# A change to a kernel

A Trainium2 kernel in raw Bass. Each change is traced through the code before it is run; then its result is given, and at the end why.

## The inputs

From the reference program:

~~~python
kernel_name = 'mk_flamingo_gated_d4_seqx_r8_bd17b5'
~~~

The reference program's inputs, by name, type and shape:

~~~text
x: float32 [32, 128, 128]
ctx_1024: float32 [32, 77, 128]
mask_BxSxS2_if1: int32 [32, 128, 77]
g_xattn: float32 [4]
g_ffn: float32 [4]
L0_xattn_W: float32 [128, 256]
L0_xattn_b: float32 [128]
L0_ffn_w_gate: float32 [384, 128]
L0_ffn_w_up: float32 [384, 128]
L0_ffn_w_down: float32 [128, 384]
L1_xattn_in_proj_weight: float32 [384, 128]
L1_xattn_in_proj_bias: float32 [384]
L1_xattn_out_w: float32 [128, 128]
L1_xattn_out_b: float32 [128]
L1_ffn_Wp: float32 [128, 128]
L1_ffn_sim_matrix: float32 [8, 128]
L1_ffn_temperature: float32 []
L1_ffn_W1: float32 [8, 128, 512]
L1_ffn_b1: float32 [8, 512]
L1_ffn_W2: float32 [8, 512, 128]
L1_ffn_b2: float32 [8, 128]
L2_xattn_Wq: float32 [128, 128]
L2_xattn_Wkv: float32 [128, 256]
L2_xattn_Wproj: float32 [128, 128]
L2_xattn_q_gamma: float32 [8]
L2_xattn_k_gamma: float32 [8]
L2_ffn_W1: float32 [128, 512]
L2_ffn_b1: float32 [512]
L2_ffn_quantum_phases: float32 [512]
L2_ffn_quantum_weights_real: float32 [512]
L2_ffn_quantum_weights_imag: float32 [512]
L2_ffn_W2: float32 [512, 128]
L2_ffn_b2: float32 [128]
L3_xattn_Wq: float32 [128, 128]
L3_xattn_Wk: float32 [128, 128]
L3_xattn_Wv: float32 [128, 128]
L3_xattn_Wo: float32 [128, 128]
L3_xattn_bo: float32 [128]
L3_ffn_gate_w: float32 [16, 128]
L3_ffn_Wg: float32 [16, 512, 128]
L3_ffn_Wu: float32 [16, 512, 128]
L3_ffn_Wd: float32 [16, 128, 512]
L3_ffn_Sg: float32 [256, 128]
L3_ffn_Su: float32 [256, 128]
L3_ffn_Sd: float32 [128, 256]
~~~

## The kernel

This version passes the check below. Parts that the changes do not touch are left out, as marked.

~~~python
from contextlib import ExitStack
import concourse.bass as bass
from concourse import mybir
F32 = mybir.dt.float32
BF16 = mybir.dt.bfloat16
I32 = mybir.dt.int32
ALU = mybir.AluOpType
ACT = mybir.ActivationFunctionType
X = mybir.AxisListType.X
RMAX = bass.bass_isa.ReduceOp.max
P = 128
D = 128
NT = 32
KEYS = 77
HEADS = 16
HD = D // HEADS
GROUPS = 4
HG = HEADS // GROUPS
NTOK = NT * P
BLK = 512
NBLK = NTOK // BLK
TB = BLK // P
MAGIC = 12582912.0
# ... lines 24 to 29 left out
class Sems:
    def __init__(self, nc, ctx, stage):
        self.nc, self.stage, self.made = nc, stage, []
        ctx.callback(self.clear)
    def one(self, name):
        self.made.append(self.nc.alloc_semaphore(f"{self.stage}_{name}"))
        return self.made[-1]
    def two(self, name):
        return [self.one(f"{name}{p}") for p in range(2)]
# ... lines 39 to 41 left out
class Chain:
    def __init__(self, eng, sem):
        self.eng, self.sem, self.n = eng, sem, 0
    def __call__(self, ins):
        ins.then_inc(self.sem, 1)
        self.n += 1
        self.eng.wait_ge(self.sem, self.n)
def constants(nc, t, d):
    with ExitStack() as ctx:
# ... lines 51 to 54 left out
        block = ctx.enter_context(nc.Block())
        @block.sync
        def _(sp):
            sp.dma_start(t["x"][:], d["x"]).then_inc(loads, 16)
            sp.dma_start(t["ctxT"][:], d["ctxT"]).then_inc(loads, 16)
            sp.dma_start(t["graw"][:, 0:4], d["g_xattn"].partition_broadcast(P)).then_inc(loads, 16)
            sp.dma_start(t["graw"][:, 4:8], d["g_ffn"].partition_broadcast(P)).then_inc(loads, 16)
            sp.wait_ge(loads, 64)
        @block.gpsimd
        def _(pool):
# ... lines 65 to 71 left out
            step(pool.affine_select(out=t["headmask"][:], in_=t["headmask"][:], compare_op=ALU.is_ge, fill=0.0,
                                    base=0, pattern=[[-HD, HEADS]], channel_multiplier=1))
            step(pool.affine_select(out=t["headmask"][:], in_=t["headmask"][:], compare_op=ALU.is_ge, fill=0.0,
                                    base=HD - 1, pattern=[[HD, HEADS]], channel_multiplier=-1))
# ... lines 76 to 81 left out
            step(pool.memset(t["minus_half"][:], -0.5))
            step(pool.memset(t["plus_half"][:], 0.5))
# ... lines 84 to 89 stand in the diff
            sc.activation(t["gate"][:], t["graw"][:], ACT.Tanh).then_inc(gates, 1)
def layernorm(nc, t, stage, row_any=None):
    with ExitStack() as ctx:
        s = Sems(nc, ctx, stage)
        steps, centred, squared, var_ready, rstd_ready, scaled, turned, kept = (
            s.one("steps"), s.one("centred"), s.one("squared"), s.one("var_ready"), s.one("rstd_ready"),
            s.two("scaled"), s.two("turned"), s.two("kept"))
        ps = t["ps"]
        small = t["small"]
        mean, var, rstd = small[:, 0:NT], small[:, NT:2 * NT], small[:, 2 * NT:3 * NT]
        x3 = t["x"][:].rearrange("p (n d) -> p n d", d=D)
        xc3 = t["xc"][:].rearrange("p (n d) -> p n d", d=D)
        wide = lambda a: a.unsqueeze(2).broadcast_to([P, NT, D])
        block = ctx.enter_context(nc.Block())
# ... lines 104 to 124 left out
        def _(pool):
            pool.wait_ge(var_ready, 1)
            pool.tensor_tensor(rstd, var, t["minus_half"][:, 0:NT], ALU.pow).then_inc(rstd_ready, 1)
        @block.tensor
        def _(pe):
            with pe.Fori(0, NBLK // 2) as j:
                for p in range(2):
                    pe.wait_ge(scaled[p], j + 1)
                    pe.wait_ge(kept[p], j)
                    for i in range(TB):
                        ins = pe.transpose(ps[:, p, i * P:i * P + P], t["stage"][p][:, i * P:i * P + P], t["ident"][:])
                    ins.then_inc(turned[p], 1)
        @block.scalar
        def _(sc):
            sc.wait_ge(centred, 1)
            sc.activation(t["xnT"][:], t["xc"][:], ACT.Square).then_inc(squared, 1)
            sc.wait_ge(rstd_ready, 1)
            with sc.Fori(0, NBLK // 2) as j:
                for p in range(2):
                    sc.wait_ge(turned[p], j + 1)
                    sc.activation(t["xnT"][:, bass.ds((2 * j + p) * BLK, BLK)], ps[:, p, :], ACT.Copy).then_inc(kept[p], 1)
# ... lines 146 to 150 left out
        ps = t["ps"]
        w = t["wstat"]
        block = ctx.enter_context(nc.Block())
        @block.sync
        def _(sp):
            sp.dma_start(w[:, 0:256], d["l0_WT"]).then_inc(loads, 16)
            sp.dma_start(t["row"][:, 0:D], d["l0_b"]).then_inc(loads, 16)
# ... lines 158 to 165 left out
                    v.tensor_scalar(t["stage"][p][:, 0:P], t["small"][:, bass.ds(2 * j + p, 1)].broadcast_to([P, P]),
                                    1.0 / KEYS, None, ALU.mult).then_inc(mean_ready[p], 1)
                    v.tensor_copy(t["stage"][p][:, P:2 * P], t["xnT"][:, bass.ds((2 * j + p) * P, P)]).then_inc(feat[p], 1)
# ... lines 169 to 171 left out
                    v.scalar_tensor_tensor(xb, ps[:, p, 0:D], t["gate"][:, 0:1], xb, ALU.mult, ALU.add).then_inc(residual[p], 1)
# ... lines 173 to 186 left out
        came, read, steps = s.two("came"), s.two("read"), s.one("steps")
        block = ctx.enter_context(nc.Block())
        n = 8
        @block.sync
        def _(sp):
            for c in range(NT // n):
                if c >= 2:
                    sp.wait_ge(read[c % 2], c // 2)
                sp.dma_start(t["maski"][c % 2][:], d["mask"][:, c * n * KEYS:(c + 1) * n * KEYS]).then_inc(came[c % 2], 16)
        @block.vector
        def _(v):
            step = Chain(v, steps)
            for c in range(NT // n):
                v.wait_ge(came[c % 2], 16 * (c // 2 + 1))
                nz = t["maskf"][:, 0:n * KEYS]
                v.tensor_scalar(nz, t["maski"][c % 2][:], 0.0, None, ALU.not_equal).then_inc(read[c % 2], 1)
                v.wait_ge(read[c % 2], c // 2 + 1)
                step(v.tensor_reduce(t["row_any"][:, c * n:c * n + n], nz.rearrange("p (n k) -> p n k", k=KEYS), X, ALU.max))
# ... lines 205 to 209 left out
        loads, made, squared, means, rooted, inverted, normed = (
            s.one("loads"), s.one("made"), s.one("squared"), s.one("means"), s.one("rooted"), s.one("inverted"), s.one("normed"))
        ps, w = t["ps"], t["wstat"]
# ... lines 213 to 215 left out
        block = ctx.enter_context(nc.Block())
        @block.sync
        def _(sp):
            sp.dma_start(w[:, 0:256], d[f"{layer}_W"][:, 0:256]).then_inc(loads, 16)
            sp.dma_start(t["cols"][:, 0:2], d[f"{layer}_gamma"]).then_inc(loads, 16)
# ... lines 221 to 230 left out
        def _(sc):
            for src, dst, wt, gamma, n, blocks, before in parts:
                with sc.Fori(0, blocks) as j:
                    sc.wait_ge(made, before + j + 1)
                    sc.activation(sq[:, 0:n], ps[:, 0, 0:n], ACT.Square).then_inc(squared, 1)
                    sc.wait_ge(means, before + j + 1)
                    sc.activation(root[:, 0:n], ps[:, 1, 0:n], ACT.Sqrt, bias=t["eps"][:]).then_inc(rooted, 1)
# ... lines 238 to 247 left out
def attention(nc, t, d, layer, gate_at, bias_qk=False, bias_v=False, bias_out=False, ready_qk=False, masked=False):
    with ExitStack() as ctx:
# ... lines 250 to 261 left out
        ps = t["ps"]
        w = t["wstat"]
        VB = ps[0:KEYS, 1, 128:128 + D]
# ... lines 265 to 270 left out
        def at(n):
            return n // 2, n % 2
        def run(eng, project, score, weigh, output=None):
# ... lines 274 to 292 left out
        block = ctx.enter_context(nc.Block())
# ... lines 294 to 322 left out
                pool.tensor_copy(t["stage"][p][:, 0:KEYS], tile_cols(t["ctxT"], j, p, KEYS)).then_inc(ctx_staged[p], 1)
# ... lines 324 to 455 left out
                v.scalar_tensor_tensor(xb, OUT, t["gate"][:, gate_at:gate_at + 1], xb, ALU.mult, ALU.add).then_inc(residual[p], 1)
# ... lines 457 to 461 left out
    C = 3
# ... lines 463 to 468 left out
        loads, steps, own_max, all_max, wq_ready, w_turned, w_kept, x_ready = (
            s.one("loads"), s.one("steps"), s.one("own_max"), s.one("all_max"), s.one("wq_ready"), s.one("w_turned"),
            s.one("w_kept"), s.one("x_ready"))
# ... lines 472 to 474 left out
        down_made, down_kept, turned, residual = s.two("down_made"), s.two("down_kept"), s.two("turned"), s.two("residual")
        ps = t["ps"]
        def sb(name, shape):
            return ctx.enter_context(nc.sbuf_tensor("l0f_" + name, shape, F32))
        up, gate = sb("up", [P, C * NTOK]), sb("gate", [P, C * NTOK])
# ... lines 480 to 484 left out
        block = ctx.enter_context(nc.Block())
        @block.sync
        def _(sp):
            sp.dma_start(wraw[:], d["l0f_W"]).then_inc(loads, 16)
# ... lines 489 to 543 left out
                    v.scalar_tensor_tensor(xb, ps[:, 2 + p, :], t["gate"][:, gate_at:gate_at + 1], xb, ALU.mult, ALU.add).then_inc(residual[p], 1)
        @block.gpsimd
        def _(pool):
            for k in range(5):
                pool.wait_ge(own_max, {0: 1, 1: 3, 2: 3, 3: 4, 4: 5}[k])
                pool.partition_all_reduce(qs[:, 4 * k + 1:4 * k + 2], qs[:, 4 * k:4 * k + 1], P, RMAX).then_inc(all_max, 1)
# ... lines 550 to 600 left out
def experts(nc, t, d, stage, E, C, kind, gate_at=None, weight=None, bias1=False, bias2=False):
    nin = 2 if kind == "glu" else 1
    width = (nin + 1) * C * P + (C if bias1 else 0)
    NQ = 2 if E > 1 else 1
    with ExitStack() as ctx:
        s = Sems(nc, ctx, stage)
        came, used = [s.one(f"came{q}") for q in range(NQ)], [s.one(f"used{q}") for q in range(NQ)]
        made, acted, h_step = s.two("made"), s.two("acted"), s.two("h_step")
        h_ready, down_made, residual = s.two("h_ready"), s.two("down_made"), s.two("residual")
        ps = t["ps"]
        def sb(name, shape):
            return ctx.enter_context(nc.sbuf_tensor(f"{stage}_sb_{name}", shape, F32))
        wb = [sb(f"w{q}", [P, width]) for q in range(NQ)]
        b2 = [sb(f"b2{q}", [1, D]) for q in range(NQ)]
        spare = sb("spare", [1, 1])
        h = [sb(f"h{p}", [P, C, BLK]) for p in range(2)]
        ga = [sb(f"ga{p}", [P, BLK]) for p in range(2)]
        sn = [sb(f"sn{p}", [P, BLK]) for p in range(2)] if kind == "sine" else None
        block = ctx.enter_context(nc.Block())
        n_in = 16 * (1 + bias2)
        def chunk_free(eng, p, m, c):
            if c >= 2:
                eng.wait_ge(h_ready[p], m * C + c - 1)
            elif p == 1:
                eng.wait_ge(h_ready[0], m * C + C - 1 + c)
            else:
                eng.wait_ge(h_ready[1], m * C)
# ... lines 628 to 642 left out
        def loops(eng, each, end=None):
# ... lines 644 to 655 left out
        HB = C // 2
# ... lines 657 to 709 left out
        def _(v):
            def end(q):
                v.memset(spare[:], 0.0).then_inc(used[q], 1)
            def each(k, q, e, j):
# ... lines 714 to 729 left out
                for p in range(2):
# ... lines 731 to 735 left out
                        v.scalar_tensor_tensor(xb, ps[:, 4 + p, :], t["gate"][:, gate_at:gate_at + 1], xb, ALU.mult, ALU.add).then_inc(residual[p], 1)
                    else:
                        for i in range(TB):
                            at = (2 * j + p) * TB + i
                            xb = t["x"][:, bass.ds(at * P, P)]
                            ins = v.scalar_tensor_tensor(xb, ps[:, 4 + p, i * P:(i + 1) * P], weight[:, bass.ds(e * NT + at, 1)], xb, ALU.mult, ALU.add)
                        ins.then_inc(residual[p], 1)
            loops(v, each, end)
def route_scores(nc, t, d, stage, E, norm):
    with ExitStack() as ctx:
        s = Sems(nc, ctx, stage + "r")
# ... lines 747 to 753 stand in the diff
        raw = ctx.enter_context(nc.sbuf_tensor(stage + "_route_raw", [P, NT, M], F32))
        sqs = [ctx.enter_context(nc.sbuf_tensor(f"{stage}_route_sq{p}", [P, BLK], F32)) for p in range(2)]
        vec = ctx.enter_context(nc.sbuf_tensor(stage + "_route_vec", [E, P], F32))
# ... lines 757 to 760 left out
        block = ctx.enter_context(nc.Block())
        @block.sync
        def _(sp):
            if norm:
                sp.dma_start(w[:, 0:128], d[f"{stage}_proj"]).then_inc(loads, 16)
                sp.dma_start(vec[:], d[f"{stage}_vec"]).then_inc(loads, 16)
                sp.dma_start(temp[:, 0:1], d[f"{stage}_temp"].partition_broadcast(P)).then_inc(loads, 16)
            else:
                sp.dma_start(G, d[f"{stage}_G"]).then_inc(loads, 16)
# ... lines 770 to 794 left out
        def _(sc):
            with sc.Fori(0, NBLK // 2) as j:
                for p in range(2):
# ... lines 798 to 802 left out
                    sc.wait_ge(made[p], j)
                    sc.activation(t["stage"][p][:], src, ACT.Copy).then_inc(kept[p], 1)
                    if norm:
# ... lines 806 to 811 stand in the diff
                pool.wait_ge(sums_ready, 1)
                pool.tensor_tensor(norms, norms, t["plus_half"][:], ALU.pow).then_inc(norms_ready, 1)
# ... lines 814 to 839 left out
                v.tensor_tensor(t["scores"][:, :, 0:E], raw[:, :, 0:E], norms.unsqueeze(2).broadcast_to([P, NT, E]), ALU.mult)
            else:
                v.tensor_copy(t["scores"][:, :, 0:E], raw[:, :, 0:E])
def top_two(nc, t, E, gate_at):
    with ExitStack() as ctx:
        s = Sems(nc, ctx, "top2")
# ... lines 846 to 852 stand in the diff
        block = ctx.enter_context(nc.Block())
        @block.gpsimd
        def _(pool):
            pool.iota(rank[:], pattern=[[0, NT], [-1, E]], base=E, channel_multiplier=0, allow_small_or_imprecise_dtypes=True).then_inc(rank_ready, 1)
        @block.vector
        def _(v):
# ... lines 859 to 869 left out
            v.tensor_tensor(p2[:], v2[:], v1[:], ALU.subtract).then_inc(shifted, 1)
            v.wait_ge(exp_ready, 1)
            step(v.tensor_scalar(p1[:], p2[:], 1.0, None, ALU.add))
# ... lines 873 to 881 stand in the diff
            sc.activation(p2[:], p2[:], ACT.Exp).then_inc(exp_ready, 1)
def top_tokens(nc, t, E, K, gate_at):
    BITS = 30
    with ExitStack() as ctx:
# ... lines 886 to 897 stand in the diff
        count, enough = sb("count", [P, E]), sb("enough", [P, E])
        ps = t["ps"]
        raw = t["scores"][:, :, 0:E]
        by_tile = lambda a: a[:].rearrange("p e n -> p n e")
        over_e = lambda a: a[:].unsqueeze(2).broadcast_to([P, NT, E])
        over_n = lambda a: a.unsqueeze(2).broadcast_to([P, E, NT])
        block = ctx.enter_context(nc.Block())
# ... lines 905 to 915 stand in the diff
        def _(sc):
            sc.wait_ge(shifted, 1)
            sc.activation(score[:], score[:], ACT.Exp).then_inc(exp_ready, 1)
        @block.tensor
        def _(pe):
            with pe.Fori(0, BITS) as j:
                pe.wait_ge(counted, j + 1)
                pe.matmul(ps[:, 0, 0:E], t["ones"][:], count[:], start=True, stop=True).then_inc(summed, 1)
            pe.wait_ge(counted, BITS + 1)
            pe.matmul(ps[:, 0, 0:E], t["ones"][:], count[:], start=True, stop=True).then_inc(summed, 1)
            flat = work[:].rearrange("p e n -> p (e n)")
            pe.wait_ge(counted, BITS + 2)
            pe.matmul(ps[:, 1, :], tri[:], flat, start=True, stop=True).then_inc(summed, 1)
            pe.matmul(ps[:, 2, :], t["ones"][:], flat, start=True, stop=True).then_inc(summed, 1)
        @block.vector
        def _(v):
            step = Chain(v, steps)
            step(v.tensor_reduce(top[:], raw, X, ALU.max))
            v.tensor_tensor(by_tile(score), raw, over_e(top), ALU.subtract).then_inc(shifted, 1)
            v.wait_ge(exp_ready, 1)
# ... lines 936 to 942 stand in the diff
                    v.wait_ge(loop_steps, j * LOOP + n)
                did(v.tensor_copy(biti[:], bit[:]), 1)
                did(v.tensor_tensor(cand[:], thr[:], biti[:].broadcast_to([P, E]), ALU.bitwise_or), 2)
                did(v.tensor_tensor(work[:], score[:], over_n(cand[:].bitcast(F32)), ALU.is_ge), 3)
                v.tensor_reduce(count[:], work[:], X, ALU.add).then_inc(counted, 1)
# ... lines 948 to 956 left out
            v.tensor_tensor(work[:], score[:], limit, ALU.is_equal).then_inc(counted, 1)
# ... lines 958 to 960 left out
            flat = lambda a: a[:].rearrange("p e n -> p (e n)")
            step(v.tensor_tensor_scan(flat(before), flat(reset), ps[:, 2, :], 0.0, ALU.mult, ALU.add))
            step(v.tensor_tensor(flat(before), flat(before), ps[:, 2, :], ALU.subtract))
            step(v.tensor_tensor(flat(before), flat(before), ps[:, 1, :], ALU.add))
# ... lines 965 to 972 stand in the diff
        loads, steps, angles, sines = s.one("loads"), s.one("steps"), s.one("angles"), s.one("sines")
        def sb(name, n):
            return ctx.enter_context(nc.sbuf_tensor("phase_" + name, [P, n], F32))
        inp, turns, whole, sc2, tmp = sb("inp", 4 * C), sb("turns", 2 * C), sb("whole", 2 * C), sb("sc2", 2 * C), sb("tmp", C)
        theta, wr, wi, b1 = (inp[:, k * C:(k + 1) * C] for k in range(4))
        block = ctx.enter_context(nc.Block())
        @block.sync
        def _(sp):
            sp.dma_start(inp[:], d["l2f_phase"]).then_inc(loads, 16)
# ... lines 982 to 1003 left out
        def _(sc):
            sc.wait_ge(angles, 1)
            sc.activation(sc2[:], turns[:], ACT.Sin, scale=TWO_PI).then_inc(sines, 1)
def build(nc, d, out, stages=range(8)):
    with ExitStack() as ctx:
        t = {}
        def sb(name, shape, dt=F32):
            t[name] = ctx.enter_context(nc.sbuf_tensor(f"sb_{name}", shape, dt))
        def sb2(name, shape, dt=F32):
            t[name] = [ctx.enter_context(nc.sbuf_tensor(f"sb_{name}{p}", shape, dt)) for p in range(2)]
        sb("x", [P, NT * D])
        sb("xc", [P, NT * D])
# ... lines 1016 to 1018 left out
        sb("gate", [P, 8])
        sb("ident", [P, P])
# ... lines 1021 to 1026 stand in the diff
        sb("onespad", [KEYS, HG, 32])
        sb("small", [P, 256])
# ... lines 1029 to 1033 left out
        sb("cols", [P, 16])
# ... lines 1035 to 1040 left out
        t["ps"] = ctx.enter_context(nc.psum_tensor("ps", [P, 8, 512], F32))
        def attention_stage(*a, **k):
            with ExitStack() as own:
                u = dict(t)
                for name, shape in (("qk", [P, P + KEYS]), ("kblk", [P, HEADS * KEYS]), ("prob", [P, HEADS, KEYS]),
                                    ("pt", [KEYS, HG, GROUPS, P]), ("oT", [P, P]), ("rden", [P, HEADS]), ("rowmax", [P, HEADS]),
# ... lines 1047 to 1060 stand in the diff
            concat_linear(nc, t, d)
        if 1 in stages:
            layernorm(nc, t, "ln1")
            quantised_ffn(nc, t, d, 4)
        if 2 in stages:
            layernorm(nc, t, "ln2")
# ... lines 1067 to 1073 stand in the diff
                t["kT"] = own.enter_context(nc.sbuf_tensor("sb_kT", [P, NT * KEYS], F32))
                rms_qk(nc, t, d, "l2x")
# ... lines 1076 to 1080 left out
        if 6 in stages:
            mask_rows(nc, t, d)
            layernorm(nc, t, "ln6", row_any=t["row_any"][:])
# ... lines 1084 to 1090 stand in the diff
            block = c2.enter_context(nc.Block())
            @block.sync
            def _(sp):
                sp.dma_start(out, t["x"][:]).then_inc(stored, 16)
                sp.wait_ge(stored, 16)
def laid_out(i):
# ... lines 1097 to 1113 left out
    def rows(w):
        E, F, _ = w.shape
        return w.reshape(E, F // P, P, D).transpose(0, 2, 1, 3).reshape(E, P, F // P * D)
    def column(b):
        E, F = b.shape
        return b.reshape(E, F // P, P).transpose(0, 2, 1)
# ... lines 1120 to 1127 stand in the diff
    f["l3f_G"] = a["L3_ffn_gate_w"].T
    turn = lambda w: w.transpose(0, 2, 1)
# ... lines 1130 to 1142 left out
~~~

## The check

Each version is built for the chip and then run in the instruction-level simulator with its race detector on. The run must end, and the outputs must be finite and agree with the reference within bounds. A version can fail by a data race, a semaphore race, a deadlock, NaN or inf, wrong values, a read of memory that it has not written, or a refusal by the build. The simulator fills memory that was never written with NaN and refuses most reads of bytes that still belong to an earlier tile.

## Change 1, to the kernel above

~~~diff
--- before.py
+++ after.py
@@ -84,6 +84,8 @@
             step(pool.memset(t["eps"][:], 1e-6))
             for b in range(2):
                 step(pool.memset(t["Vpad"][b][:], 0.0))
+            step(pool.memset(t["tri"][:], 1.0))
+            step(pool.affine_select(out=t["tri"][:], in_=t["tri"][:], compare_op=ALU.is_ge, fill=0.0, base=-1, pattern=[[1, P]], channel_multiplier=-1))
         @block.scalar
         def _(sc):
             sc.wait_ge(loads, 64)
@@ -747,7 +749,7 @@
         loads, steps, sq_ready, norm_ready, vec_ready, vec_turned, vec_kept = (
             s.one("loads"), s.one("steps"), s.one("sq_ready"), s.one("norm_ready"), s.one("vec_ready"), s.one("vec_turned"), s.one("vec_kept"))
         projected, kept, squared, made, out = s.two("projected"), s.two("kept"), s.two("squared"), s.two("made"), s.two("out")
-        sums_ready, norms_ready = s.one("sums_ready"), s.one("norms_ready")
+        sums_ready, norms_ready, reset_step = s.one("sums_ready"), s.one("norms_ready"), s.one("reset_step")
         ps, w = t["ps"], t["wstat"]
         M = E + norm
         G = w[:, 128:128 + E]
@@ -806,6 +808,9 @@
                         sc.activation(sqs[p][:], src, ACT.Square).then_inc(squared[p], 1)
         @block.gpsimd
         def _(pool):
+            pool.memset(t["reset"][:], 1.0).then_inc(reset_step, 1)
+            pool.wait_ge(reset_step, 1)
+            pool.memset(t["reset"][:, :, 0:1], 0.0)
             if norm:
                 pool.wait_ge(sq_ready, 1)
                 pool.tensor_tensor(vn[:], vn[:], t["plus_half"][0:E, 0:1], ALU.pow).then_inc(norm_ready, 1)
@@ -846,7 +851,8 @@
         steps, rank_ready, shifted, exp_ready = s.one("steps"), s.one("rank_ready"), s.one("shifted"), s.one("exp_ready")
         def sb(name, shape):
             return ctx.enter_context(nc.sbuf_tensor("top2_" + name, shape, F32))
-        rank, one, two, work, best = (sb(n, [P, NT, E]) for n in ("rank", "one", "two", "work", "best"))
+        rank, work, best = (sb(n, [P, NT, E]) for n in ("rank", "work", "best"))
+        one, two = t["hots"]
         v1, v2, first, p1, p2 = (sb(n, [P, NT]) for n in ("v1", "v2", "first", "p1", "p2"))
         sc_ = t["scores"][:, :, 0:E]
         wide = lambda a: a[:].unsqueeze(2).broadcast_to([P, NT, E])
@@ -873,9 +879,10 @@
             step(v.reciprocal(p1[:], p1[:]))
             step(v.tensor_scalar(p1[:], p1[:], t["gate"][:, gate_at:gate_at + 1], None, ALU.mult))
             step(v.tensor_tensor(p2[:], p2[:], p1[:], ALU.mult))
-            step(v.tensor_tensor(one[:], one[:], wide(p1), ALU.mult))
-            step(v.tensor_tensor(two[:], two[:], wide(p2), ALU.mult))
-            step(v.tensor_tensor(t["comb"][:, 0:E, :].rearrange("p e n -> p n e"), one[:], two[:], ALU.add))
+            step(v.tensor_tensor(t["sel"][:].rearrange("p e n -> p n e"), one[:], two[:], ALU.add))
+            step(v.tensor_tensor(work[:], one[:], wide(p1), ALU.mult))
+            step(v.tensor_tensor(best[:], two[:], wide(p2), ALU.mult))
+            step(v.tensor_tensor(t["comb"][:, 0:E, :].rearrange("p e n -> p n e"), work[:], best[:], ALU.add))
         @block.scalar
         def _(sc):
             sc.wait_ge(shifted, 1)
@@ -886,12 +893,11 @@
         s = Sems(nc, ctx, "topk")
         steps, shifted, exp_ready, loop_steps, counted, summed = (
             s.one("steps"), s.one("shifted"), s.one("exp_ready"), s.one("loop_steps"), s.one("counted"), s.one("summed"))
-        tri_steps = s.one("tri_steps")
+        start_steps = s.one("start_steps")
         def sb(name, shape, dt=F32):
             return ctx.enter_context(nc.sbuf_tensor("topk_" + name, shape, dt))
-        tri = sb("tri", [P, P])
-        score, work, sel, before = (sb(n, [P, E, NT]) for n in ("score", "work", "sel", "before"))
-        reset = sb("reset", [P, E, NT])
+        tri, reset, sel = t["tri"], t["reset"], t["sel"]
+        score, work, before = (sb(n, [P, E, NT]) for n in ("score", "work", "before"))
         top, total = sb("top", [P, NT]), sb("total", [P, NT])
         thr, cand, inc = (sb(n, [P, E], I32) for n in ("thr", "cand", "inc"))
         bit, biti = sb("bit", [P, 1]), sb("biti", [P, 1], I32)
@@ -905,11 +911,7 @@
         LOOP = 7
         @block.gpsimd
         def _(pool):
-            step = Chain(pool, tri_steps)
-            step(pool.memset(tri[:], 1.0))
-            step(pool.affine_select(out=tri[:], in_=tri[:], compare_op=ALU.is_ge, fill=0.0, base=-1, pattern=[[1, P]], channel_multiplier=-1))
-            step(pool.memset(reset[:], 1.0))
-            step(pool.memset(reset[:, :, 0:1], 0.0))
+            step = Chain(pool, start_steps)
             step(pool.memset(thr[:], 0))
             step(pool.memset(bit[:], float(2 ** (BITS - 1))))
         @block.scalar
@@ -936,7 +938,7 @@
             step(v.tensor_reduce(total[:], by_tile(score), X, ALU.add))
             step(v.reciprocal(total[:], total[:]))
             step(v.tensor_tensor(by_tile(score), by_tile(score), over_e(total), ALU.mult))
-            v.wait_ge(tri_steps, 6)
+            v.wait_ge(start_steps, 2)
             with v.Fori(0, BITS) as j:
                 def did(ins, n):
                     ins.then_inc(loop_steps, 1)
@@ -965,8 +967,349 @@
             step(v.tensor_tensor(before[:], before[:], over_n(enough[:]), ALU.is_lt))
             step(v.tensor_tensor(before[:], before[:], work[:], ALU.mult))
             step(v.tensor_tensor(sel[:], sel[:], before[:], ALU.add))
-            step(v.tensor_tensor(sel[:], sel[:], score[:], ALU.mult))
-            step(v.tensor_scalar(t["comb"][:, 0:E, :], sel[:], t["gate"][:, gate_at:gate_at + 1], None, ALU.mult))
+            step(v.tensor_tensor(score[:], sel[:], score[:], ALU.mult))
+            step(v.tensor_scalar(t["comb"][:, 0:E, :], score[:], t["gate"][:, gate_at:gate_at + 1], None, ALU.mult))
+def token_rows(nc, u, stage, E):
+    with ExitStack() as ctx:
+        s = Sems(nc, ctx, stage + "rows")
+        cleared, rows_ready, stored = s.one("cleared"), s.one("rows_ready"), s.one("stored")
+        rows = ctx.enter_context(nc.sbuf_tensor(stage + "_rows_sb", [P, NT, D + E], F32))
+        zero = ctx.enter_context(nc.sbuf_tensor(stage + "_zero", [P, D + E], F32))
+        rstd = u["small"][:, 2 * NT:3 * NT]
+        block = ctx.enter_context(nc.Block())
+        @block.gpsimd
+        def _(pool):
+            pool.memset(zero[:], 0.0).then_inc(cleared, 1)
+        @block.scalar
+        def _(sc):
+            sc.activation(rows[:, :, D:D + E], u["comb"][:].rearrange("p e n -> p n e"), ACT.Copy).then_inc(rows_ready, 1)
+        @block.vector
+        def _(v):
+            v.tensor_tensor(rows[:, :, 0:D], u["xc"][:].rearrange("p (n d) -> p n d", d=D),
+                            rstd.unsqueeze(2).broadcast_to([P, NT, D]), ALU.mult).then_inc(rows_ready, 1)
+        @block.sync
+        def _(sp):
+            by_tile = lambda a: a.rearrange("(n p) f -> p n f", p=P)
+            sp.wait_ge(cleared, 1)
+            sp.dma_start(by_tile(u["sum_rows"]), zero[:, 0:D].unsqueeze(1).broadcast_to([P, NT + TB, D])).then_inc(stored, 16)
+            sp.dma_start(by_tile(u["rows"][NTOK:NTOK + BLK, :]), zero[:].unsqueeze(1).broadcast_to([P, TB, D + E])).then_inc(stored, 16)
+            sp.wait_ge(rows_ready, 2)
+            sp.dma_start(by_tile(u["rows"][0:NTOK, :]), rows[:]).then_inc(stored, 16)
+            sp.wait_ge(stored, 48)
+def slot_lists(nc, u, stage, E, NG, two_choices):
+    NHI = NG * TB if two_choices else TB
+    CH = NT
+    NC = 2 if two_choices else E
+    with ExitStack() as ctx:
+        s = Sems(nc, ctx, stage + "slots")
+        steps, sums, iotas, lo_ready, hi_ready, hot_used, listed, hot_step, taken = (
+            s.one("steps"), s.one("sums"), s.one("iotas"), s.two("lo_ready"), s.two("hi_ready"), s.two("hot_used"),
+            s.two("listed"), s.two("hot_step"), s.two("taken"))
+        def sb(name, shape, dt=F32):
+            return ctx.enter_context(nc.sbuf_tensor(f"{stage}_slots_{name}", shape, dt))
+        rank = sb("rank", [P, E, NT])
+        lo, hi, tile = sb("lo", [P, NC * CH]), sb("hi", [P, NC * CH]), sb("tile", [P, CH])
+        iota_lo, iota_hi, iota_e, iota_g = sb("iota_lo", [P, P]), sb("iota_hi", [P, NHI]), sb("iota_e", [P, E]), sb("iota_g", [P, NG])
+        token, spare_row = sb("token", [P, 1]), sb("spare_row", [P, NG * TB])
+        lo_hot = [sb(f"lo_hot{p}", [P, CH, P], BF16) for p in range(2)]
+        hi_hot = [sb(f"hi_hot{p}", [P, CH, NHI]) for p in range(2)]
+        hi_num = [sb(f"hi_num{p}", [P, CH, 2, NHI], BF16) for p in range(2)]
+        nums = sb("nums", [P, NG * TB, 2])
+        slot, none = sb("slot", [P, NG * TB]), sb("none", [P, NG * TB])
+        if two_choices:
+            groups, first, ones_e = sb("groups", [P, E]), sb("first", [P, E]), sb("ones_e", [P, E])
+            begun = sb("begun", [P, NG, E + 1])
+            picked = sb("picked", [P, NT, E])
+            eid = sb("eid", [P, NG])
+        ps = u["ps"]
+        sel = u["sel"]
+        flat = lambda a: a[:].rearrange("p e n -> p (e n)")
+        W = E * NT
+        block = ctx.enter_context(nc.Block())
+        wide = dict(channel_multiplier=0, allow_small_or_imprecise_dtypes=True)
+        @block.gpsimd
+        def _(pool):
+            step = Chain(pool, iotas)
+            step(pool.iota(iota_lo[:], pattern=[[1, P]], base=0, **wide))
+            step(pool.iota(iota_hi[:], pattern=[[1, NHI]], base=0, **wide))
+            step(pool.iota(iota_e[:], pattern=[[1, E]], base=0, **wide))
+            step(pool.iota(iota_g[:], pattern=[[1, NG]], base=0, **wide))
+            step(pool.iota(tile[:], pattern=[[1, CH]], base=0, **wide))
+            step(pool.iota(token[:], pattern=[[0, 1]], base=1, channel_multiplier=1, allow_small_or_imprecise_dtypes=True))
+            step(pool.iota(spare_row[:], pattern=[[0, NG], [P, TB]], base=NTOK + 1, channel_multiplier=1, allow_small_or_imprecise_dtypes=True))
+        @block.tensor
+        def _(pe):
+            pe.matmul(ps[:, 1, 0:W], u["tri"][:], flat(sel), start=True, stop=True).then_inc(sums, 1)
+            pe.matmul(ps[:, 2, 0:W], u["ones"][:], flat(sel), start=True, stop=True).then_inc(sums, 1)
+            def product(j, p, first, last):
+                pe.wait_ge(lo_ready[p], j + 1)
+                pe.wait_ge(hi_ready[p], 2 * j + 2)
+                if not two_choices:
+                    pe.wait_ge(taken[p], j)
+                bank = 4 if two_choices else 4 + p
+                for i in range(CH):
+                    ins = pe.matmul(ps[:, bank, 0:2 * NHI], lo_hot[p][:, i, :], hi_num[p][:, i, :, :].rearrange("p k h -> p (k h)"),
+                                    start=(first and i == 0), stop=(last and i == CH - 1))
+                ins.then_inc(listed[p], 1)
+            if two_choices:
+                product(0, 0, True, False)
+                product(0, 1, False, True)
+            else:
+                with pe.Fori(0, NC // 2) as j:
+                    for p in range(2):
+                        product(j, p, True, True)
+        @block.vector
+        def _(v):
+            step = Chain(v, steps)
+            v.wait_ge(sums, 2)
+            step(v.tensor_tensor_scan(flat(rank), flat(u["reset"]), ps[:, 2, 0:W], 0.0, ALU.mult, ALU.add))
+            if two_choices:
+                v.wait_ge(iotas, 7)
+                step(v.tensor_scalar(groups[:], rank[:, :, NT - 1], 1.0 / BLK, (BLK - 1.0) / BLK - 0.5 + 0.5 / BLK, ALU.mult, ALU.add))
+                step(v.tensor_scalar(groups[:], groups[:], MAGIC, MAGIC, ALU.add, ALU.subtract))
+                step(v.memset(ones_e[:], 1.0))
+                step(v.tensor_tensor_scan(first[:], ones_e[:], groups[:], 0.0, ALU.mult, ALU.add))
+                step(v.tensor_tensor(first[:], first[:], groups[:], ALU.subtract))
+                step(v.memset(begun[:], 0.0))
+                step(v.tensor_tensor(begun[:, :, 0:E], iota_g[:].unsqueeze(2).broadcast_to([P, NG, E]),
+                                     first[:].unsqueeze(1).broadcast_to([P, NG, E]), ALU.is_ge))
+                step(v.tensor_tensor(u["of_expert"][:], begun[:, :, 0:E], begun[:, :, 1:E + 1], ALU.subtract))
+                step(v.tensor_tensor(begun[:, :, 0:E], u["of_expert"][:], iota_e[:].unsqueeze(1).broadcast_to([P, NG, E]), ALU.mult))
+                step(v.tensor_reduce(eid[:], begun[:, :, 0:E], X, ALU.add))
+                step(v.tensor_scalar(eid[:], eid[:], float(P), token[:], ALU.mult, ALU.add))
+                step(v.tensor_scalar(u["w_rows"][:], eid[:], -1.0, None, ALU.add))
+            step(v.tensor_tensor(flat(rank), flat(rank), ps[:, 2, 0:W], ALU.subtract))
+            step(v.tensor_tensor(flat(rank), flat(rank), ps[:, 1, 0:W], ALU.add))
+            if two_choices:
+                step(v.scalar_tensor_tensor(rank[:], first[:].unsqueeze(2).broadcast_to([P, E, NT]), float(BLK), rank[:], ALU.mult, ALU.add))
+                for c, hot in enumerate(u["hots"]):
+                    step(v.tensor_tensor(picked[:], hot[:], rank[:].rearrange("p e n -> p n e"), ALU.mult))
+                    step(v.tensor_reduce(lo[:, c * NT:(c + 1) * NT], picked[:], X, ALU.add))
+            else:
+                v.wait_ge(iotas, 7)
+                step(v.tensor_tensor(u["of_expert"][:], iota_g[:].unsqueeze(2).broadcast_to([P, NG, E]),
+                                     iota_e[:].unsqueeze(1).broadcast_to([P, NG, E]), ALU.is_equal))
+                step(v.tensor_copy(lo[:], flat(rank)))
+            step(v.tensor_scalar(hi[:], lo[:], 1.0 / P, -0.5 + 0.5 / P, ALU.mult, ALU.add))
+            step(v.tensor_scalar(hi[:], hi[:], MAGIC, MAGIC, ALU.add, ALU.subtract))
+            step(v.scalar_tensor_tensor(lo[:], hi[:], -float(P), lo[:], ALU.mult, ALU.add))
+            if not two_choices:
+                step(v.scalar_tensor_tensor(hi[:], hi[:], 1.0, flat(sel), ALU.add, ALU.mult))
+                step(v.tensor_scalar(hi[:], hi[:], -1.0, None, ALU.add))
+            def chunk(j, p):
+                at = bass.ds((2 * j + p) * CH, CH)
+                v.wait_ge(listed[p], j)
+                v.tensor_tensor(lo_hot[p][:], iota_lo[:].unsqueeze(1).broadcast_to([P, CH, P]),
+                                lo[:, at].unsqueeze(2).broadcast_to([P, CH, P]), ALU.is_equal).then_inc(lo_ready[p], 1)
+                v.tensor_tensor(hi_hot[p][:], iota_hi[:].unsqueeze(1).broadcast_to([P, CH, NHI]),
+                                hi[:, at].unsqueeze(2).broadcast_to([P, CH, NHI]), ALU.is_equal).then_inc(hot_step[p], 1)
+                v.wait_ge(hot_step[p], j + 1)
+                v.tensor_scalar(hi_num[p][:, :, 0, :], hi_hot[p][:], token[:], None, ALU.mult).then_inc(hi_ready[p], 1)
+                v.tensor_tensor(hi_num[p][:, :, 1, :], hi_hot[p][:], tile[:].unsqueeze(2).broadcast_to([P, CH, NHI]), ALU.mult).then_inc(hi_ready[p], 1)
+            def take(j, p):
+                v.wait_ge(listed[p], j + 1)
+                at = bass.ds((2 * j + p) * NHI, NHI) if not two_choices else slice(0, NHI)
+                bank = 4 if two_choices else 4 + p
+                v.tensor_copy(nums[:, at, :].rearrange("p h k -> p k h"), ps[:, bank, 0:2 * NHI].rearrange("p (k h) -> p k h", k=2)).then_inc(taken[p], 1)
+            if two_choices:
+                chunk(0, 0)
+                chunk(0, 1)
+                take(0, 1)
+                v.wait_ge(taken[1], 1)
+            else:
+                chunk(0, 0)
+                with v.Fori(0, NC // 2 - 1) as j:
+                    chunk(j, 1)
+                    take(j, 0)
+                    chunk(j + 1, 0)
+                    take(j, 1)
+                chunk(NC // 2 - 1, 1)
+                take(NC // 2 - 1, 0)
+                take(NC // 2 - 1, 1)
+                v.wait_ge(taken[0], NC // 2)
+                v.wait_ge(taken[1], NC // 2)
+            step(v.scalar_tensor_tensor(slot[:], nums[:, :, 1], float(P), nums[:, :, 0], ALU.mult, ALU.add))
+            step(v.scalar_tensor_tensor(none[:], slot[:], 0.0, spare_row[:], ALU.is_equal, ALU.mult))
+            step(v.scalar_tensor_tensor(slot[:], slot[:], -1.0, none[:], ALU.add, ALU.add))
+            step(v.tensor_copy(u["slots"][:], slot[:]))
+def gathered_experts(nc, u, d, stage, E, NG, C, kind, bias1=False, bias2=False):
+    nin = 2 if kind == "glu" else 1
+    width = (nin + 1) * C * P + (C if bias1 else 0) + (D if bias2 else 0)
+    HB = C // 2
+    RW = D + E
+    chosen = "w_rows" in u
+    with ExitStack() as ctx:
+        s = Sems(nc, ctx, stage)
+        w_came, x_came, x_turned, x_kept, weighed, w_step = (
+            s.two("w_came"), s.two("x_came"), s.two("x_turned"), s.two("x_kept"), s.two("weighed"), s.two("w_step"))
+        gi_ready, si_ready, wi_ready, spare_step = s.two("gi_ready"), s.two("si_ready"), s.two("wi_ready"), s.one("spare_step")
+        made, acted, h_ready, down_made, y_ready, added = (
+            s.two("made"), s.two("acted"), s.two("h_ready"), s.two("down_made"), s.two("y_ready"), s.two("added"))
+        back = [s.one(f"back{q}") for q in range(4)]
+        ps = u["ps"]
+        def sb2(name, shape, dt=F32):
+            return [ctx.enter_context(nc.sbuf_tensor(f"{stage}_g_{name}{p}", shape, dt)) for p in range(2)]
+        wb, xg, xgT, h, ga = sb2("w", [P, width]), sb2("xg", [P, TB, RW]), sb2("xgT", [P, BLK]), sb2("h", [P, C, BLK]), sb2("ga", [P, BLK])
+        wmul, wsel, y = sb2("wmul", [P, TB, E]), sb2("wsel", [P, TB]), sb2("y", [P, TB, D])
+        gi, si, wi, spare = sb2("gi", [P, TB], I32), sb2("si", [P, TB], I32), sb2("wi", [P, 1], I32), sb2("spare", [P, 1])
+        block = ctx.enter_context(nc.Block())
+        def at(g):
+            return g // 2, g % 2
+        def run(eng, turn, up, down, start=None):
+            turn(0, 0)
+            with eng.Fori(0, (NG - 1) // 2) as j:
+                for p in range(2):
+                    up(j, p)
+                    turn(j + p, 1 - p)
+                    down(j, p)
+            for g in range((NG - 1) // 2 * 2, NG):
+                up(*at(g))
+                if g + 1 < NG:
+                    turn(*at(g + 1))
+                down(*at(g))
+        def chunk_free(eng, j, p, c):
+            if c >= 2:
+                eng.wait_ge(h_ready[p], j * C + c - 1)
+            elif p == 1:
+                eng.wait_ge(h_ready[0], j * C + C - 1 + c)
+            else:
+                eng.wait_ge(h_ready[1], j * C)
+        def group(j, p):
+            return bass.ds(2 * j + p, 1)
+        @block.gpsimd
+        def _(pool):
+            def load_rows(j, p):
+                pool.wait_ge(x_turned[p], j)
+                pool.wait_ge(weighed[p], j)
+                pool.tensor_copy(gi[p][:], u["slots"][:, bass.ds((2 * j + p) * TB, TB)]).then_inc(gi_ready[p], 1)
+                pool.wait_ge(gi_ready[p], j + 1)
+                pool.tensor_copy(spare[0][:], spare[1][:])
+                for i in range(TB):
+                    pool.indirect_dma_start(out=xg[p][:, i, :], out_offset=None, in_=u["rows"],
+                                            in_offset=bass.IndirectOffsetOnAxis(ap=gi[p][:, i:i + 1], axis=0)).then_inc(x_came[p], 16)
+            def load_weights(j, p):
+                if chosen:
+                    pool.wait_ge(down_made[p], j)
+                    pool.tensor_copy(wi[p][:], u["w_rows"][:, group(j, p)]).then_inc(wi_ready[p], 1)
+                    pool.wait_ge(wi_ready[p], j + 1)
+                    pool.tensor_copy(spare[0][:], spare[1][:])
+                    pool.indirect_dma_start(out=wb[p][:], out_offset=None, in_=d[f"{stage}_W"],
+                                            in_offset=bass.IndirectOffsetOnAxis(ap=wi[p][:, 0:1], axis=0)).then_inc(w_came[p], 16)
+            def add_rows(j, p):
+                pool.wait_ge(y_ready[p], j + 1)
+                pool.wait_ge(added[p], 16 * TB * j)
+                pool.wait_ge(added[1 - p], 16 * TB * (j + p))
+                pool.tensor_copy(si[p][:], u["slots"][:, bass.ds((2 * j + p) * TB, TB)]).then_inc(si_ready[p], 1)
+                pool.wait_ge(si_ready[p], j + 1)
+                pool.tensor_copy(spare[0][:], spare[1][:])
+                for i in range(TB):
+                    pool.indirect_dma_start(out=u["sum_rows"], out_offset=bass.IndirectOffsetOnAxis(ap=si[p][:, i:i + 1], axis=0),
+                                            in_=y[p][:, i, :], in_offset=None, compute_op=ALU.add).then_inc(added[p], 16)
+            pool.memset(spare[1][:], 0.0).then_inc(spare_step, 1)
+            pool.wait_ge(spare_step, 1)
+            for p in range(2):
+                load_rows(0, p)
+                load_weights(0, p)
+            with pool.Fori(0, NG // 2 - 1) as j:
+                for p in range(2):
+                    load_rows(j + 1, p)
+                    add_rows(j, p)
+                    load_weights(j + 1, p)
+            for g in range(NG // 2 * 2 - 2, NG):
+                if g + 2 < NG:
+                    load_rows(*at(g + 2))
+                add_rows(*at(g))
+                if g + 2 < NG:
+                    load_weights(*at(g + 2))
+        @block.sync
+        def _(sp):
+            if not chosen:
+                with sp.Fori(0, NG // 2) as j:
+                    for p in range(2):
+                        sp.wait_ge(down_made[p], j)
+                        sp.dma_start(wb[p][:], d[f"{stage}_W"][group(j, p), :, :].rearrange("e p n -> (e p) n")).then_inc(w_came[p], 16)
+            sp.wait_ge(added[0], 16 * TB * ((NG + 1) // 2))
+            sp.wait_ge(added[1], 16 * TB * (NG // 2))
+            sums = u["sum_rows"][0:NTOK, :].rearrange("(n p) f -> p n f", p=P)
+            for q in range(4):
+                tiles = slice(q * NT // 4, (q + 1) * NT // 4)
+                sp.dma_start(u["xc"][:].rearrange("p (n d) -> p n d", d=D)[:, tiles, :], sums[:, tiles, :]).then_inc(back[q], 16)
+        @block.tensor
+        def _(pe):
+            def turn(j, p):
+                pe.wait_ge(x_came[p], 16 * TB * (j + 1))
+                pe.wait_ge(x_kept[p], j)
+                for i in range(TB):
+                    ins = pe.transpose(ps[:, 6 + p, i * P:(i + 1) * P], xg[p][:, i, 0:D], u["ident"][:])
+                ins.then_inc(x_turned[p], 1)
+            def up(j, p):
+                pe.wait_ge(x_kept[p], j + 1)
+                pe.wait_ge(w_came[p], 16 * (j + 1))
+                for c in range(C):
+                    b = c % 2
+                    chunk_free(pe, j, p, c)
+                    for i in range(nin):
+                        ins = pe.matmul(ps[:, 2 * b + i, :], wb[p][:, (i * C + c) * P:(i * C + c + 1) * P], xgT[p][:], start=True, stop=True)
+                    ins.then_inc(made[b], 1)
+            def down(j, p):
+                pe.wait_ge(h_ready[p], (j + 1) * C)
+                pe.wait_ge(y_ready[p], j)
+                for i in range(TB):
+                    dst = ps[:, 4 + p, i * P:(i + 1) * P]
+                    for c in range(C):
+                        ins = pe.matmul(dst, h[p][:, c, i * P:(i + 1) * P], wb[p][:, (nin * C + c) * P:(nin * C + c + 1) * P],
+                                        start=(c == 0), stop=(c == C - 1 and not bias2))
+                    if bias2:
+                        ins = pe.matmul(dst, u["ones"][0:1, 0:P], wb[p][0:1, width - D:width], start=False, stop=True)
+                ins.then_inc(down_made[p], 1)
+            run(pe, turn, up, down)
+        @block.scalar
+        def _(sc):
+            def turn(j, p):
+                sc.wait_ge(x_turned[p], j + 1)
+                sc.activation(xgT[p][:], ps[:, 6 + p, :], ACT.Copy).then_inc(x_kept[p], 1)
+            def up(j, p):
+                n = (2 * j + p) * HB
+                sc.wait_ge(w_came[p], 16 * (j + 1))
+                for c in range(C):
+                    b = c % 2
+                    sc.wait_ge(made[b], n + c // 2 + 1)
+                    if kind == "glu":
+                        chunk_free(sc, j, p, c)
+                        sc.activation(ga[b][:], ps[:, 2 * b, :], ACT.Gelu).then_inc(acted[b], 1)
+                    else:
+                        at_b1 = (nin + 1) * C * P + c
+                        sc.wait_ge(down_made[p], j)
+                        sc.activation(h[p][:, c, :], ps[:, 2 * b, :], ACT.Gelu, bias=wb[p][:, at_b1:at_b1 + 1]).then_inc(h_ready[p], 1)
+            run(sc, turn, up, lambda j, p: None)
+        @block.vector
+        def _(v):
+            def turn(j, p):
+                v.wait_ge(x_came[p], 16 * TB * (j + 1))
+                v.wait_ge(w_step[p], j)
+                v.tensor_tensor(wmul[p][:], xg[p][:, :, D:D + E], u["of_expert"][:, group(j, p), :].broadcast_to([P, TB, E]), ALU.mult).then_inc(w_step[p], 1)
+                v.wait_ge(w_step[p], j + 1)
+                v.wait_ge(y_ready[p], j)
+                v.tensor_reduce(wsel[p][:], wmul[p][:], X, ALU.add).then_inc(weighed[p], 1)
+            def up(j, p):
+                n = (2 * j + p) * HB
+                if kind == "glu":
+                    for c in range(C):
+                        b = c % 2
+                        v.wait_ge(acted[b], n + c // 2 + 1)
+                        v.wait_ge(down_made[p], j)
+                        v.tensor_tensor(h[p][:, c, :], ga[b][:], ps[:, 2 * b + 1, :], ALU.mult).then_inc(h_ready[p], 1)
+            def down(j, p):
+                v.wait_ge(down_made[p], j + 1)
+                v.wait_ge(weighed[p], j + 1)
+                v.wait_ge(added[p], 16 * TB * j)
+                v.tensor_tensor(y[p][:], ps[:, 4 + p, :].rearrange("p (i d) -> p i d", d=D),
+                                wsel[p][:].unsqueeze(2).broadcast_to([P, TB, D]), ALU.mult).then_inc(y_ready[p], 1)
+            run(v, turn, up, down)
+            for q in range(4):
+                cols = slice(q * NT * D // 4, (q + 1) * NT * D // 4)
+                v.wait_ge(back[q], 16)
+                v.tensor_tensor(u["x"][:, cols], u["x"][:, cols], u["xc"][:, cols], ALU.add)
 def sine_constants(nc, t, d, C=4):
     with ExitStack() as ctx:
         s = Sems(nc, ctx, "phase")
@@ -1021,6 +1364,7 @@
         sb("identb", [P, P], BF16)
         sb("ones", [P, P])
         sb("minus_half", [P, 256])
+        sb("tri", [P, P])
         sb("plus_half", [P, 32])
         sb("headmask", [P, HEADS])
         sb("blockones", [P, P])
@@ -1047,14 +1391,23 @@
                                     ("rowsum", [P, HEADS])):
                     u[name] = [own.enter_context(nc.sbuf_tensor(f"{a[0]}_{name}{p}", shape, F32)) for p in range(2)]
                 attention(nc, u, d, *a, **k)
-        def routed(stage, E, gate_at, select, norm, *a, **kw):
+        def routed(stage, E, NG, gate_at, select, norm, *a, two_choices=False, **kw):
             with ExitStack() as own:
                 u = dict(t)
-                u["scores"] = own.enter_context(nc.sbuf_tensor(stage + "_route_scores", [P, NT, E], F32))
-                u["comb"] = own.enter_context(nc.sbuf_tensor(stage + "_route_comb", [P, E, NT], F32))
+                def sb(name, shape, dt=F32):
+                    return own.enter_context(nc.sbuf_tensor(f"{stage}_route_{name}", shape, dt))
+                u["scores"], u["comb"], u["sel"], u["reset"] = sb("scores", [P, NT, E]), sb("comb", [P, E, NT]), sb("sel", [P, E, NT]), sb("reset", [P, E, NT])
+                u["slots"], u["of_expert"] = sb("slots", [P, NG * TB], I32), sb("of_expert", [P, NG, E])
+                if two_choices:
+                    u["hots"] = [sb("one", [P, NT, E]), sb("two", [P, NT, E])]
+                    u["w_rows"] = sb("w_rows", [P, NG], I32)
+                u["rows"] = nc.dram_tensor(stage + "_rows", (NTOK + BLK, D + E), F32).ap()
+                u["sum_rows"] = nc.dram_tensor(stage + "_sum_rows", (NTOK + BLK, D), F32).ap()
                 route_scores(nc, u, d, stage, E, norm)
                 select(u)
-                experts(nc, u, d, stage, E, *a, weight=u["comb"][:].rearrange("p e n -> p (e n)"), **kw)
+                token_rows(nc, u, stage, E)
+                slot_lists(nc, u, stage, E, NG, two_choices)
+                gathered_experts(nc, u, d, stage, E, NG, *a, **kw)
         constants(nc, t, d)
         if 0 in stages:
             layernorm(nc, t, "ln0")
@@ -1067,7 +1420,7 @@
             attention_stage("l1x", 1, bias_qk=True, bias_v=True, bias_out=True)
         if 3 in stages:
             layernorm(nc, t, "ln3")
-            routed("l1f", 8, 5, lambda u: top_two(nc, u, 8, 5), True, 4, "gelu", bias1=True, bias2=True)
+            routed("l1f", 8, (2 * NTOK + 8 * (BLK - 1)) // BLK, 5, lambda u: top_two(nc, u, 8, 5), True, 4, "gelu", two_choices=True, bias1=True, bias2=True)
         if 4 in stages:
             layernorm(nc, t, "ln4")
             with ExitStack() as own:
@@ -1084,7 +1437,7 @@
             attention_stage("l3x", 3, bias_out=True, masked=True)
         if 7 in stages:
             layernorm(nc, t, "ln7")
-            routed("l3f", 16, 7, lambda u: top_tokens(nc, u, 16, NTOK * 2 // 16, 7), False, 4, "glu")
+            routed("l3f", 16, 16, 7, lambda u: top_tokens(nc, u, 16, BLK, 7), False, 4, "glu")
             experts(nc, t, d, "l3s", 1, 2, "glu", gate_at=7)
         with ExitStack() as c2:
             stored = c2.enter_context(nc.semaphore("stored"))
@@ -1120,8 +1473,8 @@
     up, gate, down = a["L0_ffn_w_up"], a["L0_ffn_w_gate"], a["L0_ffn_w_down"]
     f["l0f_W"] = np.concatenate([rows(up[None])[0], rows(gate[None])[0], down], 1)
     f["l1f_proj"], f["l1f_vec"], f["l1f_temp"] = a["L1_ffn_Wp"].T, a["L1_ffn_sim_matrix"], a["L1_ffn_temperature"].reshape(1)
-    f["l1f_W"] = np.concatenate([a["L1_ffn_W1"], rows(a["L1_ffn_W2"]), column(a["L1_ffn_b1"])], 2)
-    f["l1f_b2"] = a["L1_ffn_b2"]
+    b2 = np.broadcast_to(a["L1_ffn_b2"][:, None], (8, P, D))
+    f["l1f_W"] = np.concatenate([a["L1_ffn_W1"], rows(a["L1_ffn_W2"]), column(a["L1_ffn_b1"]), b2], 2).reshape(8 * P, -1)
     f["l2f_W"] = np.concatenate([a["L2_ffn_W1"][None], rows(a["L2_ffn_W2"][None]), column(a["L2_ffn_b1"][None])], 2)
     f["l2f_b2"] = a["L2_ffn_b2"][None]
     f["l2f_phase"] = np.concatenate([column(a[f"L2_ffn_{n}"][None])[0] for n in ("quantum_phases", "quantum_weights_real", "quantum_weights_imag", "b1")], 1)
~~~

### Trace

Step 1, the hunks in order.
- `constants`: `t["tri"]` gets a memset and an affine_select on Pool.
- `route_scores`: new semaphore `reset_step`; Pool fills `t["reset"]`.
- `top_two`: `one, two = t["hots"]` stay unscaled; `sel`, `work`, `best` and `comb` are written.
- `top_tokens`: `tri`, `reset`, `sel` come from `t`; the wait falls from 6 to 2; `score` takes the product.
- `token_rows`: DRAM `rows` and `sum_rows`, 4608 rows each.
- `slot_lists`: banks 1, 2, 4, 5; slot indices.
- `gathered_experts`: banks 0 to 7, indirect gathers, accumulating scatters.
- `build` and `laid_out`: new buffers, NG = 23 and 16, `l1f_W` made 2-D with b2 appended.

Step 2, tri and reset. Is tri exclusive? `base=-1, pattern=[[1, P]], channel_multiplier=-1` keeps i - p - 1 >= 0, so tri[p,i] is 1 for p < i, and the matmul counts earlier partitions. `step` waits after each instruction. For reset, `pool.wait_ge(reset_step, 1)` separates the two overlapping memsets. The block ends before `select(u)` opens another one.

Step 3, `top_tokens`. The four removed Pool steps leave thr and bit, so the chain reaches exactly 2, which `v.wait_ge(start_steps, 2)` asks for. `sel` stays binary because the product now goes to `score`. Its first write is in lines 948-956, left out; the visible `sel[:], sel[:], before[:]` add already needed that write under the same name.

Step 4, `top_two`. Are the hots still one-hot when read? The two in-place scalings are gone and the products go to `work` and `best`, each under `step`. `sel` = one + two, 0 or 1. The construction of the hots is left out.

Step 5, `token_rows`. Scalar writes columns D:D+E and vector 0:D, one increment each, and sync waits for 2. `stored` reaches 48 from three DMAs and is only waited for at 48, so no partial count matters. The zero source is broadcast, which a source may be; 36 tiles times 128 is 4608 rows. Is `small[:, 2 * NT:3 * NT]` still rstd? The layernorm wrote it; the `norms` definition in lines 757-760 is left out, so an overwrite cannot be read off the page. `xc` is the centred data, so xc * rstd is the normalised row.

Step 6, slot arithmetic. `groups` is count/512 + 511/512 - 0.5 + 0.5/512, rounded: 0 gives 0.499, 0; 1 gives 0.501, 1; 512 gives 1.499, 1. The total is at most (8192 + 4088)//512 = 23. `begun[:, :, E]` stays 0, so spare groups go to expert 7 and `w_rows` is at most 7*128 + 127 = 1023, in range. `hi` is the floor of lo/128. Unselected pairs give hi = -1, which matches no iota. An empty slot has sum 0 and becomes NTOK + p + 128*i, at most 4607: in bounds and distinct inside a group. Token numbers 1 to 128 and tiles 0 to 31 are exact in bf16, and the products accumulate in fp32.

Step 7, `slot_lists` ordering. With 16 experts, `chunk(0,0)` runs; at j = 0 `chunk(0,1)`, `take(0,0)`, `chunk(1,0)`, which waits listed[0] >= 1, already met by the take. PE's product(1,0) waits taken[0] >= 1 before it reuses bank 4. A middle trip j = 3 has the same shape, and j = 6 makes chunk(7,0); the tail runs chunk(7,1) and both takes. With two choices there is one group in bank 4: start on the first matmul of product(0,0), stop at the end of product(0,1), width 2*92 = 184 of 512 columns. `take(0, 1)` waits listed[1], which follows product 0 in TensorE's program order. `hi_num` reads `hi_hot` only after `hot_step`, covering the Vector read-after-write which the Trainium skill's VectorE page says the drain does not make safe. Both tensors read from PSUM appear one per instruction. Pool reaches the 7 iotas waited for.

Step 8, does `gathered_experts` lock up? PE at NG = 23: turn(0,0), then j = 0 to 10 cover groups 0 to 21 with turn reaching (11,0), and the tail does 22. Pool preloads groups 0 and 1; j = 0 to 9 add groups 0 to 19; the tail adds 20, 21, 22 and loads 22. At j = 0 Pool's load_rows(1,0) needs x_turned[0] and weighed[0] at 1, both from turn(0,0). add_rows(0,0) needs y_ready[0], whose PE down(0,0) comes after turn(0,1), with rows already preloaded. PE's turn(1,0) comes after up(0,1) and those rows were issued before add_rows(0,0). Trip j = 5 shifts every count by five trips' worth. NG = 16: PE loops 7 trips, then 14 and 15; Pool's tail is 14 and 15. No cycle appears. Sync waits for 64*12 and 64*11 at NG = 23, exactly the totals.

Step 9, buffer reuse. `xg` and `gi` are rewritten after x_turned and weighed, and those imply x_came was full. `wb` waits down_made, which implies scalar's bias reads through h_ready. `xgT` is rewritten after x_turned[p] >= j + 1, issued behind up(j-1,p) on TensorE, which completes matmuls in order. Banks 4+p wait y_ready, 6+p wait x_kept, and 0 to 3 go through `chunk_free`: for p = 1, c = 0 the threshold is j*C + 3, chunk 2 of the previous group, the last user of b = 0. `wsel` waits y_ready[p] >= j; `y` waits added. Each x_came or added wait is on a multiple of 64 with no later DMA on that semaphore issued before the wait is met.

Step 10, accumulating scatters. The Trainium skill's DMA page warns that two accumulates on the same bytes lose an addition. A token lies in two experts, thus in two groups; can those overlap? For p = 1, `added[1 - p]` must reach 64*(j+1), which is group 2j complete; for p = 0 it must reach 64*j, group 2j-1. Inside a group the four DMAs carry one expert's distinct tokens and distinct spare rows. Disjoint by value; whether the detector treats index-driven rows by value is not shown.

Step 11, operands and data. `l1f_W` width is 512 + 512 + 4 + 128 = 1156, equal to `width`; b1 is at 1024 + c and b2 at `width - D`. The b2 matmul contracts one partition with `start=False` after the group began. Space: the largest new set is about 65 KiB in `slot_lists`, below the two 48 KiB buffers of `quantised_ffn`. Nothing on Pool touches PSUM.

Step 12, weighing. No certain fault emerged. The remaining doubts are `small` in left-out lines and the detector's view of the four scatters in flight. The riskiest new access is the scatter into `sum_rows`, closed between groups by `pool.wait_ge(added[1 - p], 16 * TB * (j + p))`. The forecast is a pass.

Verdict before the run: it passes the check (chance of passing: 77 in 100).

### Result

The version passed the check.

## Why change 1 passed

A near version failed with a data race:

~~~text
RaceCondition: Single-core race (core 0)
READ(l1f_sum_rows) without proper synchronization with prior op WRITE(l1f_sum_rows) that updates l1f_added0 to 80, but this READ only waited on l1f_added0 >= 64 since its last clear or decrement (64 increments before that are not counted). Both are SDMA packets (numbered per (queue, engine) ring, over the whole run, in the order their producers registered them): prior is packet #32 on SWDGE queue 0 (qPoolDynamic) engine 8; current is packet #33 on SWDGE queue 0 (qPoolDynamic) engine 8: same ring (engine 8), but no packet from #32 up to (not including) #33 carries DMB, and a bit on the later pa [cut]
[cut]
~~~

From that version to this one (the hunks that bear on the fault; 3 others are left out):

~~~diff
--- before.py
+++ after.py
@@ -992,6 +992,6 @@
             by_tile = lambda a: a.rearrange("(n p) f -> p n f", p=P)
             sp.wait_ge(cleared, 1)
-            sp.dma_start(by_tile(u["sum_rows"]), zero[:, 0:D].unsqueeze(1).broadcast_to([P, NT + 1, D])).then_inc(stored, 16)
-            sp.dma_start(u["rows"][NTOK:NTOK + P, :], zero[:]).then_inc(stored, 16)
+            sp.dma_start(by_tile(u["sum_rows"]), zero[:, 0:D].unsqueeze(1).broadcast_to([P, NT + TB, D])).then_inc(stored, 16)
+            sp.dma_start(by_tile(u["rows"][NTOK:NTOK + BLK, :]), zero[:].unsqueeze(1).broadcast_to([P, TB, D + E])).then_inc(stored, 16)
             sp.wait_ge(rows_ready, 2)
             sp.dma_start(by_tile(u["rows"][0:NTOK, :]), rows[:]).then_inc(stored, 16)
@@ -1011,5 +1011,5 @@
         lo, hi, tile = sb("lo", [P, NC * CH]), sb("hi", [P, NC * CH]), sb("tile", [P, CH])
         iota_lo, iota_hi, iota_e, iota_g = sb("iota_lo", [P, P]), sb("iota_hi", [P, NHI]), sb("iota_e", [P, E]), sb("iota_g", [P, NG])
-        token, spare_row = sb("token", [P, 1]), sb("spare_row", [P, 1])
+        token, spare_row = sb("token", [P, 1]), sb("spare_row", [P, NG * TB])
         lo_hot = [sb(f"lo_hot{p}", [P, CH, P], BF16) for p in range(2)]
         hi_hot = [sb(f"hi_hot{p}", [P, CH, NHI]) for p in range(2)]
@@ -1037,5 +1037,5 @@
             step(pool.iota(tile[:], pattern=[[1, CH]], base=0, **wide))
             step(pool.iota(token[:], pattern=[[0, 1]], base=1, channel_multiplier=1, allow_small_or_imprecise_dtypes=True))
-            step(pool.iota(spare_row[:], pattern=[[0, 1]], base=NTOK + 1, channel_multiplier=1, allow_small_or_imprecise_dtypes=True))
+            step(pool.iota(spare_row[:], pattern=[[0, NG], [P, TB]], base=NTOK + 1, channel_multiplier=1, allow_small_or_imprecise_dtypes=True))
         @block.tensor
         def _(pe):
@@ -1130,5 +1130,5 @@
                 v.wait_ge(taken[1], NC // 2)
             step(v.scalar_tensor_tensor(slot[:], nums[:, :, 1], float(P), nums[:, :, 0], ALU.mult, ALU.add))
-            step(v.tensor_scalar(none[:], slot[:], 0.0, spare_row[:], ALU.is_equal, ALU.mult))
+            step(v.scalar_tensor_tensor(none[:], slot[:], 0.0, spare_row[:], ALU.is_equal, ALU.mult))
             step(v.scalar_tensor_tensor(slot[:], slot[:], -1.0, none[:], ALU.add, ALU.add))
             step(v.tensor_copy(u["slots"][:], slot[:]))
@@ -1400,6 +1402,6 @@
                     u["hots"] = [sb("one", [P, NT, E]), sb("two", [P, NT, E])]
                     u["w_rows"] = sb("w_rows", [P, NG], I32)
-                u["rows"] = nc.dram_tensor(stage + "_rows", (NTOK + P, D + E), F32).ap()
-                u["sum_rows"] = nc.dram_tensor(stage + "_sum_rows", (NTOK + P, D), F32).ap()
+                u["rows"] = nc.dram_tensor(stage + "_rows", (NTOK + BLK, D + E), F32).ap()
+                u["sum_rows"] = nc.dram_tensor(stage + "_sum_rows", (NTOK + BLK, D), F32).ap()
                 route_scores(nc, u, d, stage, E, norm)
                 select(u)
~~~

The easiest place to break is inside one group. `add_rows` issues four accumulating scatters with no wait between them, so they must never touch the same row of `sum_rows`. Tokens within one expert are distinct; empty slots are the danger.

This version gives them `pattern=[[0, NG], [P, TB]]` with `base=NTOK + 1`. Column i of partition p therefore goes to row NTOK + p + 128·i, at most 4607 of 4608.

The near version had `spare_row` as `[P, 1]` with `pattern=[[0, 1]]`. Every empty slot of partition p went to row NTOK + p in all four scatters.

Its message fits: `l1f_added0` at 64 means group 0 is complete, and 80 is the first scatter of group 2. The next packet on the same ring reads after waiting only for 64. The pair is likely the first and second scatter of group 2, both holding an empty slot on one partition.

The rule comes from the Trainium skill's DMA page: an accumulate reads its destination and writes it later, so another write in between is lost, and sharing a ring does not order the two. The message applies the same rule. The larger DRAM tensors and `NT + TB` zeroing follow from the extra spare rows. No chip run of either version is shown.

The trace in hindsight. The forecast was right. Step 6 ("at most 4607: in bounds and distinct inside a group") and step 10 ("distinct spare rows") decided it. Step 12 names only the wait between groups as the closing line; the near version raced inside a group, which that wait does not cover.

Step 11 is false in "about 65 KiB": `slot_lists` with NG = 23 and E = 8 sums to 70,040 bytes, 68.4 KiB, still below the two 48 KiB buffers.

Steps 3, 4 and 5 rested on left-out lines for the first write of `sel`, the hots and `small`; the pass settles these for the simulator. Step 10's question about index-driven rows is settled as far as this: these four scatters pass once their rows differ. Step 10 is false for one stage in "A token lies in two experts": that holds for `top_two`, but in `top_tokens` each expert picks its own 512 tokens, so a token may lie in any number of groups. The waits between groups cover that case too.

To carry over. When several accumulating scatters are in flight without waits between them, compute the row each one uses for empty slots as well as for real entries, and check that no row appears in two of them.
